# A change to a kernel

A Trainium2 kernel in raw Bass. Each change is traced through the code before it is run; then its result is given, and at the end why.

## The inputs

From the reference program:

~~~python
kernel_name = 'mk_decoder_preln_d1_seqx_r4_86ef7a'
~~~

The reference program's inputs, by name, type and shape:

~~~text
x: float32 [16, 128, 1024]
ctx_4096: float32 [16, 128, 1024]
L0_attn_weight_qkv: float32 [6144, 1024]
L0_attn_weight_proj: float32 [1024, 4096]
L0_xattn_Wq: float32 [1024, 1024]
L0_xattn_bq: float32 [1024]
L0_xattn_Wk: float32 [1024, 1024]
L0_xattn_bk: float32 [1024]
L0_xattn_Wv: float32 [1024, 1024]
L0_xattn_bv: float32 [1024]
L0_xattn_interference: float32 [16, 4, 4]
L0_xattn_amp: float32 [1]
L0_xattn_Wo: float32 [1024, 1024]
L0_xattn_bo: float32 [1024]
L0_ffn_U_top: float32 [1024, 64]
L0_ffn_S_top: float32 [64]
L0_ffn_Vh_top: float32 [64, 1024]
L0_ffn_U_tail: float32 [1024, 960]
L0_ffn_S_tail: float32 [960]
L0_ffn_Vh_tail: float32 [960, 1024]
L0_ffn_U_tail_r: float32 [1024, 4]
L0_ffn_S_tail_r: float32 [4]
L0_ffn_Vh_tail_r: float32 [4, 1024]
L0_ffn_alpha: float32 [64]
L0_ffn_beta: float32 [64]
L0_ffn_D: float32 [4]
L0_ffn_R: float32 [4, 4]
L0_ffn_bias: float32 [1024]
~~~

## The kernel

This version passes the check below. Parts that the changes do not touch are left out, as marked.

~~~python
import numpy as np
import concourse.bass as bass
from concourse import mybir
from contextlib import ExitStack
F32 = mybir.dt.float32
F32R = mybir.dt.float32r
ALU = mybir.AluOpType
ACT = mybir.ActivationFunctionType
AX = mybir.AxisListType
P = 128
D = 1024
KC = D // P
HALF = 512
TOKENS = 2048
TILES = 4
BT = TILES * P
BLOCKS = TOKENS // BT
EPS = 1e-5
MASKED = -1e30
SEQ = 16
KVH = 8
QPG = 4
HD = 128
SELF_SCALE = 1.0 / HD ** 0.5
QW = 32
QUADS = P // QW
CH = D // P
SLOTS = 8
DK = 16
MS = 4
CROSS_SCALE = 1.0 / DK ** 0.5
R_TOP = 64
R_INT = 4
def f32(ap):
    return ap.bitcast(F32)
def three_passes(nc, out, parts, first=True, last=True):
    for i, (ah, al, bh, bl) in enumerate(parts):
        nc.tensor.matmul(out, ah, bh, start=(first and i == 0), stop=False)
        nc.tensor.matmul(out, ah, bl, start=False, stop=False)
        ins = nc.tensor.matmul(out, al, bh, start=False, stop=(last and i == len(parts) - 1))
    return ins
def tile_of(array, index):
    return array[bass.ds(index, 1)].rearrange("a p n -> (a p) n")
def constants_phase(nc, sems, ident, causal_t, coef, bias_qkv, eps, b_nat, inter_rows, inter_all, amp_col):
    with ExitStack() as ctx:
        def sb(name, shape, dt=F32):
            return ctx.enter_context(nc.sbuf_tensor(name, shape, dt))
        def sem(name):
            return sems.enter_context(nc.semaphore(name))
# ... lines 50 to 59 left out
        bias_ps = ctx.enter_context(nc.psum_tensor("bias_ps", [P, HALF], F32))
        small_loaded = sem("set_small_loaded")
        masks_built = sem("set_masks_built")
        mix_steps = sem("set_mix_steps")
        bias_mixed = sem("set_bias_mixed")
        block = ctx.enter_context(nc.Block())
        @block.sync
        def _(sp):
            sp.dma_start(inter[:], inter_rows).then_inc(small_loaded, 16)
            sp.dma_start(amp[:], amp_col).then_inc(small_loaded, 16)
            sp.dma_start(bias_raw[:], b_nat).then_inc(small_loaded, 16)
            sp.dma_start(coef[:], inter_all).then_inc(small_loaded, 16)
# ... lines 72 to 90 left out
        def _(dve):
            nc.vector.memset(eps[:], EPS).then_inc(mix_steps, 1)
            dve.wait_ge(masks_built, 8)
            nc.vector.tensor_reduce(same_m[:], ident[:].rearrange("p (k j) -> p j k", j=MS), AX.X,
                                    ALU.add).then_inc(mix_steps, 1)
            for q in range(QUADS):
                rows = slice(q * QW, (q + 1) * QW)
                nc.vector.tensor_copy(causal_t[rows], causal[rows, rows])
            dve.wait_ge(small_loaded, 64)
            nc.vector.tensor_scalar(amp01[:], amp[:], 0.1, None, ALU.mult).then_inc(mix_steps, 1)
            dve.wait_ge(mix_steps, 3)
            for c in range(CH):
                ins = nc.vector.scalar_tensor_tensor(mix_rows[:, c], inter[:, c], amp01[:], same_m[:],
                                                     ALU.mult, ALU.add)
            ins.then_inc(mix_steps, 1)
            dve.wait_ge(mix_steps, 4)
            hd = same_hd[:].rearrange("p (h d) -> p h d", h=2)
            mv = mix[:].rearrange("p c (h j d) -> p c h j d", h=2, j=MS)
            for c in range(CH):
                for h in range(2):
                    ins = nc.vector.tensor_tensor(
                        mv[:, c, h], hd[:, h].unsqueeze(1).broadcast_to([P, MS, DK]),
                        mix_rows[:, c].unsqueeze(2).broadcast_to([P, MS, DK]), ALU.mult)
            ins.then_inc(mix_steps, 1)
            nc.vector.memset(same_i[:], 0.0).then_inc(mix_steps, 1)
            dve.wait_ge(mix_steps, 6)
            for i in range(MS):
                ins = nc.vector.memset(same_i[:, :, i, :, i], 1.0)
            ins.then_inc(mix_steps, 1)
            dve.wait_ge(mix_steps, 7)
            nc.vector.scalar_tensor_tensor(coef[:].rearrange("p c i h j -> p (c i h j)"),
                                           coef[:].rearrange("p c i h j -> p (c i h j)"), amp01[:],
# ... lines 123 to 127 left out
        def _(pe):
            pe.wait_ge(mix_steps, 5)
            pe.wait_ge(small_loaded, 64)
            for c in range(CH):
                ins = nc.tensor.matmul(bias_ps[:, c * 3:c * 3 + 3], mix[:, c], bias_raw[:, c],
                                       start=True, stop=True)
            ins.then_inc(bias_mixed, 1)
class NormBuffers:
    GROUPS = 2 * TILES
    def __init__(self, nc, ctx, sems, tag, eps, offset=None):
        self.nc, self.eps, self.offset = nc, eps, offset
        def sb(name, shape, dt=F32):
            return ctx.enter_context(nc.sbuf_tensor(f"{tag}_{name}", shape, dt))
        def sem(name):
            return sems.enter_context(nc.semaphore(f"{tag}_{name}"))
# ... lines 143 to 150 left out
        self.loaded = [sem(f"x_loaded{t}") for t in range(TILES)]
        self.offset_added = sem("offset_added") if offset is not None else None
        self.stats_done = sem("stats_done")
        self.moments_done = sem("moments_done")
# ... lines 155 to 173 left out
    def deviations(self, act, b):
        act.wait_ge(self.moments_done, b * TILES + TILES)
        self.nc.scalar.activation(self.std[:], self.mv[:, :, 1], ACT.Sqrt, bias=self.eps[:]
                                  ).then_inc(self.std_done, 1)
    def normalise(self, dve, b):
        nc = self.nc
        dve.wait_ge(self.std_done, b + 1)
        nc.vector.reciprocal(self.rstd[:], self.std[:]).then_inc(self.rstd_done, 1)
        dve.wait_ge(self.rstd_done, b + 1)
        for t in range(TILES):
            nc.vector.tensor_scalar(self.x[:, t], self.x[:, t], self.mv[:, t, 0:1], self.rstd[:, t:t + 1],
                                    ALU.subtract, ALU.mult).then_inc(self.normal, 1)
    def turn(self, pe, b, r, ident, bank):
        t, half = r // 2, r % 2
        pe.wait_ge(self.normal, b * TILES + (t + 1))
        for k in range(4):
            ins = self.nc.tensor.transpose(bank[:, k * P:(k + 1) * P],
                                           self.x[:, t, (4 * half + k) * P:(4 * half + k + 1) * P], ident[:])
        ins.then_inc(self.turned, 1)
    def part(self, a, r):
        t, half = r // 2, r % 2
        return a[:, 4 * half:4 * half + 4, t * P:(t + 1) * P]
    def high(self, act, b, r, bank):
        act.wait_ge(self.turned, b * self.GROUPS + (r + 1))
        self.nc.scalar.activation(self.part(self.xh, r), bank[:].rearrange("p (k n) -> p k n", k=4), ACT.Copy
                                  ).then_inc(self.hi_done, 1)
    def low(self, dve, b, r, bank):
        dve.wait_ge(self.hi_done, b * self.GROUPS + (r + 1))
        self.nc.vector.tensor_tensor(self.part(self.xl, r), bank[:].rearrange("p (k n) -> p k n", k=4),
                                     f32(self.part(self.xh, r)), ALU.subtract).then_inc(self.lo_done, 1)
class Step:
    def __init__(self, b, g, par, proj=True, attn=True, nxt=True, next_g=None, cross=False, norm=False,
                 steady=True):
        self.b, self.g, self.par = b, g, par
        self.n = b * 8 + g
        self.m = self.n + (-1)
        self.proj, self.attn = proj, attn
        self.nxt = nxt
        self.next_g = g + 1 if next_g is None else next_g
        self.cross = cross
        self.norm = norm
        self.steady = steady
        self.attn_g = 7 if cross else g + (-1)
        self.attn_b = b + (-1) if cross else b
def pipeline(eng, first_block, step):
    def inner(b, steady):
        with eng.Fori(0, 3) as i:
            step(Step(b, i * 2 + 1, 1, steady=steady))
            step(Step(b, i * 2 + 2, 0, steady=steady))
    first_block()
    step(Step(0, 0, 0, attn=False, steady=False))
    with eng.Fori(0, BLOCKS - 1) as b:
        inner(b, True)
        step(Step(b, 7, 1, next_g=0, norm=True))
        step(Step(b + 1, 0, 0, cross=True))
    b = BLOCKS - 1
    inner(b, False)
    step(Step(b, 7, 1, nxt=False, steady=False))
    step(Step(b, 8, 0, proj=False, nxt=False, steady=False))
def self_attention_phase(nc, sems, ident, causal_t, coef, eps, x_rows, wqkv, wproj, w_turned, w_folded_hi, w_folded_lo, x1):
    U = 2 + QPG
    PR = TILES * 2
    with ExitStack() as ctx:
        def sb(name, shape, dt=F32):
            return ctx.enter_context(nc.sbuf_tensor(name, shape, dt))
        def bank(name):
            return ctx.enter_context(nc.psum_tensor(name, [P, HALF], F32))
        def sem(name):
            return sems.enter_context(nc.semaphore(name))
        ln = NormBuffers(nc, ctx, sems, "sa_ln", eps)
        acc = sb("sa_acc", [P, TILES, D])
        wraw = sb("sa_wraw", [P, 3, D])
        wh = sb("sa_wh", [P, 3, D], F32R)
        wl = sb("sa_wl", [P, 3, D], F32R)
        praw = sb("sa_praw", [P, QPG, D])
        ph = sb("sa_ph", [P, QPG, D], F32R)
        pl = sb("sa_pl", [P, QPG, D], F32R)
        kT = sb("sa_kT", [P, 2, BT])
        qT = sb("sa_qT", [P, 2, QPG, BT])
        vT = sb("sa_vT", [P, BT])
        vh = sb("sa_vh", [P, 2, TILES, HD], F32R)
        vl = sb("sa_vl", [P, 2, TILES, HD], F32R)
        BLK = TILES * QPG
        masked = sb("sa_masked", [P, BLK, QW])
        probs = sb("sa_probs", [P, BLK, QW])
        probsT = masked
        diagh = sb("sa_diagh", [P, BLK, QUADS, QW], F32R)
        diagl = sb("sa_diagl", [P, BLK, QUADS, QW], F32R)
        top = sb("sa_top", [P, BLK])
        total = sb("sa_total", [P, BLK])
        inv = sb("sa_inv", [P, BLK])
        oh = sb("sa_oh", [P, 2, QPG * P], F32R)
        ol = sb("sa_ol", [P, 2, QPG * P], F32R)
        raw = sb("sa_raw", [P, D])
        term = sb("sa_term", [P, HALF])
        foldh = sb("sa_foldh", [P, D], F32R)
        foldl = sb("sa_foldl", [P, D], F32R)
        mixed = f32(foldl[:])
        u_ps = [bank(f"sa_u{i}") for i in range(2)]
        pr_ps = [bank(f"sa_pr{i}") for i in range(2)]
        s_ps, v_ps = bank("sa_s"), bank("sa_vt")
        o_ps = [bank(f"sa_o{i}") for i in range(2)]
        turn_ps = [s_ps, o_ps[0], o_ps[1], v_ps]
        wraw_loaded = [sem(f"sa_wraw_loaded{i}") for i in range(3)]
        praw_loaded = [sem(f"sa_praw_loaded{i}") for i in range(QPG)]
        acc_loaded = [sem(f"sa_acc_loaded{t}") for t in range(TILES)]
        x1_stored = [sem(f"sa_x1_stored{t}") for t in range(TILES)]
        w_hi = sem("sa_w_hi")
        w_split = sem("sa_w_split")
        p_hi = sem("sa_p_hi")
        p_split = sem("sa_p_split")
        u_done = sem("sa_u_done")
        u_copied = sem("sa_u_copied")
        v_turned = sem("sa_v_turned")
        v_hi = sem("sa_v_hi")
        v_copied = sem("sa_v_copied")
        s_done = sem("sa_s_done")
        s_masked = sem("sa_s_masked")
        s_shifted = sem("sa_s_shifted")
        exp_done = sem("sa_exp_done")
        soft_steps = sem("sa_soft_steps")
        TURNED, TOPPED, SUMMED, INVERTED, SCALED, SPREAD = range(1, 7)
        diag_hi = sem("sa_diag_hi")
        diag_ready = sem("sa_diag_ready")
        diag_zeroed = sem("sa_diag_zeroed")
        o_done = sem("sa_o_done")
        o_hi = sem("sa_o_hi")
        o_split = sem("sa_o_split")
        pr_done = sem("sa_pr_done")
        pr_free = sem("sa_pr_free")
        raw_loaded = sem("sa_raw_loaded")
        mix_steps = sem("sa_mix_steps")
        fold_hi = sem("sa_fold_hi")
        fold_split = sem("sa_fold_split")
        fold_stored = sem("sa_fold_stored")
        HEAD_MIXES = 2 * MS - 1
        MIXES = 2 * HEAD_MIXES
        block = ctx.enter_context(nc.Block())
        @block.sync
        def _(sp):
            def weights(g, n, u):
                sp.wait_ge(w_split, n * U + (u + 1))
                sp.dma_start(wraw[:, u % 3], tile_of(wqkv, g * U + u)).then_inc(wraw_loaded[u % 3], 16)
            def load_x(b):
                for t in range(TILES):
                    sp.dma_start(ln.x[:, t], tile_of(x_rows, b * TILES + t)).then_inc(ln.loaded[t], 16)
            def load_acc(b):
                for t in range(TILES):
                    sp.dma_start(acc[:, t], tile_of(x_rows, b * TILES + t)).then_inc(acc_loaded[t], 16)
            def first_block():
                load_x(0)
                for u in range(U):
                    weights(0, 0, u)
            def step(s):
                if s.steady:
                    sp.wait_ge(mix_steps, s.m * MIXES + MIXES)
                    sp.dma_start(raw[:], tile_of(w_turned, s.m)).then_inc(raw_loaded, 16)
                if s.proj and s.attn:
                    for u in range(4, U):
                        weights(s.g, s.n, u)
                if s.proj:
                    for h in range(QPG):
                        sp.wait_ge(p_split, s.n * QPG + (h + 1))
                        sp.dma_start(praw[:, h], tile_of(wproj, s.g * QPG + h)).then_inc(praw_loaded[h], 16)
                if s.norm:
                    sp.wait_ge(ln.turned, s.b * ln.GROUPS + ln.GROUPS)
                    load_x(s.b + 1)
                if s.nxt:
                    for u in range(4):
                        weights(s.next_g, s.n + 1, u)
                if s.steady:
                    sp.wait_ge(fold_split, s.m + 1)
                    sp.dma_start(tile_of(w_folded_hi, s.m), f32(foldh[:])).then_inc(fold_stored, 16)
                    sp.dma_start(tile_of(w_folded_lo, s.m), f32(foldl[:])).then_inc(fold_stored, 16)
                if s.proj and not s.attn:
                    load_acc(0)
                if s.cross or not s.proj:
                    for t in range(TILES):
                        sp.wait_ge(pr_free, s.m * PR + (2 * t + 4))
                        sp.dma_start(tile_of(x1, s.attn_b * TILES + t), acc[:, t]).then_inc(x1_stored[t], 16)
                if s.cross:
                    for t in range(TILES):
                        sp.wait_ge(x1_stored[t], s.b * 16)
                        sp.dma_start(acc[:, t], tile_of(x_rows, s.b * TILES + t)).then_inc(acc_loaded[t], 16)
            pipeline(sp, first_block, step)
            for t in range(TILES):
                sp.wait_ge(x1_stored[t], 16 * BLOCKS)
            sp.wait_ge(fold_stored, 32 * (3 * CH + 1))
        @block.gpsimd
        def _(pool):
            pool.sem_inc(w_split, 3)
            pool.sem_inc(p_split, QPG)
            pool.sem_inc(mix_steps, MIXES)
            nc.gpsimd.memset(f32(diagh[:]), 0.0).then_inc(diag_zeroed, 1)
            nc.gpsimd.memset(f32(diagl[:]), 0.0).then_inc(diag_zeroed, 1)
            def weights(n, u):
                pool.wait_ge(w_hi, n * U + (u + 1))
                nc.gpsimd.tensor_tensor(wl[:, u % 3], wraw[:, u % 3], f32(wh[:, u % 3]), ALU.subtract
                                        ).then_inc(w_split, 1)
            def first_block():
                for u in range(3):
                    weights(0, u)
            def mix_rows(s, h, terms):
                if not s.steady:
                    return
                done = s.m * MIXES + (MIXES + h * HEAD_MIXES)
                if h == 0 and 0 in terms:
                    pool.wait_ge(raw_loaded, s.m * 16 + 16)
                    pool.wait_ge(fold_stored, s.m * 32 + 32)
                chunk = coef[:, 7:8] if s.cross else coef[:, bass.ds(s.attn_g, 1)]
                chunk = chunk.rearrange("p a i h j -> p (a i) h j")
                rows = mixed.rearrange("p (k h n) -> p h k n", h=2, n=P // 2)[:, h]
                in_rows = raw[:].rearrange("p (k h i d) -> p h i k d", h=2, i=MS, d=DK)[:, h]
                for i in terms:
                    if i > 1 or (i == 1 and h):
                        pool.wait_ge(mix_steps, done + (2 * i - 1))
                    out_rows = rows if i == 0 else term[:].rearrange("p (k n) -> p k n", k=KC)
                    nc.gpsimd.tensor_tensor(
                        out_rows.rearrange("p k (j d) -> p k j d", j=MS),
                        in_rows[:, i].unsqueeze(2).broadcast_to([P, KC, MS, DK]),
                        chunk[:, i, h].unsqueeze(1).unsqueeze(3).broadcast_to([P, KC, MS, DK]), ALU.mult
                    ).then_inc(mix_steps, 1)
                    if i > 0:
                        pool.wait_ge(mix_steps, done + 2 * i)
                        nc.gpsimd.tensor_tensor(rows, rows, term[:].rearrange("p (k n) -> p k n", k=KC), ALU.add
                                                ).then_inc(mix_steps, 1)
            def fold_low(s):
                if not s.steady:
                    return
                pool.wait_ge(fold_hi, s.m + 1)
                nc.gpsimd.tensor_tensor(foldl[:], mixed, f32(foldh[:]), ALU.subtract).then_inc(fold_split, 1)
            def step(s):
                def out_weights(hs):
                    if not s.attn:
                        return
                    for h in hs:
                        pool.wait_ge(p_hi, s.m * QPG + (h + 1))
                        nc.gpsimd.tensor_tensor(pl[:, h], praw[:, h], f32(ph[:, h]), ALU.subtract
                                                ).then_inc(p_split, 1)
                def low_probs():
                    if not s.attn:
                        return
                    pool.wait_ge(diag_zeroed, 2)
                    for q in range(QUADS):
                        rows = slice(q * QW, (q + 1) * QW)
                        pool.wait_ge(diag_hi, s.m * QUADS + (q + 1))
                        if q > 0:
                            pool.wait_ge(diag_ready, s.m * QUADS + q)
                        nc.gpsimd.tensor_tensor(diagl[rows, :, q], probsT[rows], f32(diagh[rows, :, q]), ALU.subtract
                                                ).then_inc(diag_ready, 1)
                    pool.wait_ge(diag_ready, s.m * QUADS + QUADS)
                mix_rows(s, 0, [0, 1, 2])
                low_probs()
                if s.proj:
                    weights(s.n, 3)
                out_weights(range(QPG))
                if s.proj:
                    weights(s.n, 4)
                    mix_rows(s, 0, [3])
                    mix_rows(s, 1, [0, 1])
                    weights(s.n, 5)
                    mix_rows(s, 1, [2, 3])
                if s.nxt:
                    weights(s.n + 1, 0)
                    fold_low(s)
                    weights(s.n + 1, 1)
                    weights(s.n + 1, 2)
            pipeline(pool, first_block, step)
        @block.tensor
        def _(pe):
            pe.sem_inc(pr_done, 1)
            pe.sem_inc(o_done, 1)
            def turn_groups(b, rs):
                for r in rs:
                    if r >= 4:
                        pe.wait_ge(ln.lo_done, b * ln.GROUPS + (r - 3))
                    ln.turn(pe, b, r, ident, turn_ps[r % 4])
            def first_block():
                turn_groups(0, range(8))
            def step(s):
                n, m, mp = s.n, s.m, 1 - s.par
                def unit(u):
                    if not s.proj:
                        return
                    if u == 0:
                        pe.wait_ge(ln.lo_done, s.b * ln.GROUPS + ln.GROUPS)
                    pe.wait_ge(w_split, n * U + (u + 4))
                    pe.wait_ge(u_copied, n * U + (u + 1))
                    three_passes(nc, u_ps[u % 2][:],
                                 [(wh[:, u % 3, k * P:(k + 1) * P], wl[:, u % 3, k * P:(k + 1) * P],
                                   ln.xh[:, k], ln.xl[:, k]) for k in range(KC)]).then_inc(u_done, 1)
                def turn_v():
                    if not s.proj:
                        return
                    pe.wait_ge(u_copied, n * U + 4)
                    pe.wait_ge(v_copied, n + 1)
                    for t in range(TILES):
                        ins = nc.tensor.transpose(v_ps[:, t * P:(t + 1) * P], vT[:, t * P:(t + 1) * P], ident[:])
                    ins.then_inc(v_turned, 1)
                def scores():
                    if not s.attn:
                        return
                    pe.wait_ge(u_copied, n * U + 2)
                    if s.cross:
                        pe.wait_ge(ln.lo_done, s.b * ln.GROUPS + 5)
                    pe.wait_ge(s_masked, m + 1)
                    for t in range(TILES):
                        for q in range(QUADS):
                            rows = slice(q * QW, (q + 1) * QW)
                            cols = slice(t * P + q * QW, t * P + (q + 1) * QW)
                            ins = nc.tensor.matmul(s_ps[rows, t * P:(t + 1) * P], kT[:, mp, cols], qT[:, mp, :, cols],
                                                   start=True, stop=True)
                    ins.then_inc(s_done, 1)
                def mix_values(t):
                    if not s.attn:
                        return
                    if t == 0:
                        pe.wait_ge(v_copied, n + 1)
                        pe.wait_ge(diag_ready, m * QUADS + QUADS)
                    pe.wait_ge(o_split, m * TILES + (t + 1))
                    heads = slice(t * QPG, (t + 1) * QPG)
                    three_passes(nc, o_ps[t % 2][:],
                                 [(vh[:, mp, t], vl[:, mp, t], diagh[:, heads].rearrange("p h q n -> p (h q n)"),
                                   diagl[:, heads].rearrange("p h q n -> p (h q n)"))]).then_inc(o_done, 1)
                def project(t):
                    if not s.attn:
                        return
                    if t == 0:
                        pe.wait_ge(p_split, m * QPG + 2 * QPG)
                    pe.wait_ge(o_split, m * TILES + (t + 3))
                    for half in range(2):
                        pe.wait_ge(pr_free, m * PR + (2 * t + half + 1))
                        cols = slice(half * HALF, (half + 1) * HALF)
                        ins = three_passes(nc, pr_ps[half][:],
                                           [(oh[:, t % 2, h * P:(h + 1) * P], ol[:, t % 2, h * P:(h + 1) * P],
                                             ph[:, h, cols], pl[:, h, cols]) for h in range(QPG)])
                        ins.then_inc(pr_done, 1)
                scores()
                unit(0)
                unit(1)
                unit(2)
                turn_v()
                mix_values(0)
                unit(3)
                mix_values(1)
                project(0)
                unit(4)
                mix_values(2)
                project(1)
                mix_values(3)
                unit(5)
                if s.norm:
                    pe.wait_ge(o_split, m * TILES + (TILES + 2))
                    pe.wait_ge(v_copied, n + 2)
                    turn_groups(s.b + 1, range(4))
                project(2)
                project(3)
                if s.norm:
                    turn_groups(s.b + 1, range(4, 8))
            pipeline(pe, first_block, step)
        @block.scalar
        def _(act):
            act.sem_inc(u_copied, 2)
            act.sem_inc(fold_stored, 32)
            def weights(n, u):
                act.wait_ge(wraw_loaded[u % 3], n * 32 + (16 * (u // 3) + 16))
                nc.scalar.activation(wh[:, u % 3], wraw[:, u % 3], ACT.Copy).then_inc(w_hi, 1)
            def first_block():
                for u in range(3):
                    weights(0, u)
                ln.deviations(act, 0)
                for r in range(8):
                    ln.high(act, 0, r, turn_ps[r % 4])
            def step(s):
                n, m = s.n, s.m
                dst = [kT[:, s.par], vT[:]] + [qT[:, s.par, h] for h in range(QPG)]
                def copy_unit(u):
                    if not s.proj:
                        return
                    act.wait_ge(u_done, n * U + (u + 1))
                    nc.scalar.activation(dst[u], u_ps[u % 2][:], ACT.Copy).then_inc(u_copied, 1)
                    if u < 3:
                        weights(n, u + 3)
                    elif s.nxt:
                        weights(n + 1, u - 3)
                def copy_v():
                    if not s.proj:
                        return
                    act.wait_ge(v_turned, n + 1)
                    nc.scalar.activation(vh[:, s.par].rearrange("p t d -> p (t d)"), v_ps[:], ACT.Copy
                                         ).then_inc(v_hi, 1)
                def high_fold():
                    if not s.steady:
                        return
                    act.wait_ge(mix_steps, m * MIXES + 2 * MIXES)
                    act.wait_ge(fold_stored, m * 32 + 32)
                    nc.scalar.activation(foldh[:], mixed, ACT.Copy).then_inc(fold_hi, 1)
                def out_weights(hs):
                    if not s.attn:
                        return
                    act.wait_ge(pr_done, m * PR + 1)
                    for h in hs:
                        act.wait_ge(praw_loaded[h], n * 16)
                        nc.scalar.activation(ph[:, h], praw[:, h], ACT.Copy).then_inc(p_hi, 1)
                def exps():
                    if not s.attn:
                        return
                    act.wait_ge(s_shifted, m + 1)
                    nc.scalar.activation(probs[:], probs[:], ACT.Exp, scale=SELF_SCALE).then_inc(exp_done, 1)
                def high_o(t):
                    if not s.attn:
                        return
                    act.wait_ge(o_done, m * TILES + (t + 2))
                    nc.scalar.activation(oh[:, t % 2], o_ps[t % 2][:], ACT.Copy).then_inc(o_hi, 1)
                def spread_probs():
                    if not s.attn:
                        return
                    act.wait_ge(diag_zeroed, 2)
                    act.wait_ge(o_done, m * TILES + 1)
                    act.wait_ge(soft_steps, m * SPREAD + SPREAD)
                    for q in range(QUADS):
                        rows = slice(q * QW, (q + 1) * QW)
                        nc.scalar.activation(diagh[rows, :, q], probsT[rows], ACT.Copy).then_inc(diag_hi, 1)
                exps()
                out_weights([0, 1])
                copy_unit(0)
                out_weights([2])
                spread_probs()
                out_weights([3])
                copy_unit(1)
                copy_unit(2)
                copy_v()
                high_o(0)
                copy_unit(3)
                high_o(1)
                copy_unit(4)
                high_fold()
                if s.norm:
                    ln.deviations(act, s.b + 1)
                high_o(2)
                high_o(3)
                copy_unit(5)
                if s.norm:
                    for r in range(8):
# ... lines 618 to 620 left out
        def _(dve):
# ... lines 622 to 625 left out
            def first_block():
                ln.moments(dve, 0)
                ln.normalise(dve, 0)
                for r in range(8):
                    ln.low(dve, 0, r, turn_ps[r % 4])
            def step(s):
                m = s.m
                def low_v():
                    if not s.proj:
                        return
                    dve.wait_ge(v_hi, s.n + 1)
                    nc.vector.tensor_tensor(vl[:, s.par].rearrange("p t d -> p (t d)"), v_ps[:],
                                            f32(vh[:, s.par]).rearrange("p t d -> p (t d)"), ALU.subtract
                                            ).then_inc(v_copied, 1)
# ... lines 640 to 667 left out
                def low_o(t):
                    dve.wait_ge(o_hi, m * TILES + (t + 1))
                    nc.vector.tensor_tensor(ol[:, t % 2], o_ps[t % 2][:], f32(oh[:, t % 2]), ALU.subtract
                                            ).then_inc(o_split, 1)
                def add_projected(t):
                    dve.wait_ge(acc_loaded[t], s.attn_b * 16 + 16)
                    for half in range(2):
                        dve.wait_ge(pr_done, m * PR + (2 * t + half + 2))
                        part = acc[:, t, half * HALF:(half + 1) * HALF]
                        nc.vector.tensor_tensor(part, pr_ps[half][:], part, ALU.add).then_inc(pr_free, 1)
                def next_moments(t):
                    if s.norm:
                        ln.moments(dve, s.b + 1, [t])
# ... lines 681 to 702 left out
class CrossStep:
    def __init__(self, n):
        self.n, self.m = n, n - 1
        self.b, self.g = n // CH, n % CH
        self.proj = n < BLOCKS * CH
        self.attn = n > 0
        self.attn_b, self.attn_g = self.m // CH, self.m % CH
        self.next = n + 1 < BLOCKS * CH
        self.next_g = (self.g + 1) % CH
        self.more = self.proj and self.b < BLOCKS - 1
        self.first = self.g == 0 and self.proj
        self.closing = self.attn and self.attn_g == CH - 1
        self.last = self.g == CH - 1 and self.more
def cross_attention_phase(nc, sems, ident, bias_qkv, eps, x1, ctxT, w_folded_hi, w_folded_lo, wo, k_parts, q_parts,
                          x2):
    PR = TILES * 2
    U = 3
    WHICH = [1, 0, 2]
    PAIRS = SLOTS // 2
    PC = P // PAIRS
    PARTS = 3
    KSTACK = 16 * PARTS * 2
    QSTACK = 16 * PARTS
    STEPS = [CrossStep(n) for n in range(BLOCKS * CH + 1)]
    TURNS = [0, 2, 4, 6, 1, 3, 5, 7]
    EARLY = 2
    DP = 32
    SH = SLOTS // 2
    VW = 2 * (DK + DP)
    with ExitStack() as ctx:
        def sb(name, shape, dt=F32):
            return ctx.enter_context(nc.sbuf_tensor(name, shape, dt))
        def psum(name, cols=HALF):
            return ctx.enter_context(nc.psum_tensor(name, [P, cols], F32))
        def sem(name):
            return sems.enter_context(nc.semaphore(name))
# ... lines 739 to 806 left out
        def pr_bank(t, half):
            return o_ps if (t, half) == (TILES - 1, 1) else x_ps
        def raw_context(b, k):
            return craw[:] if b else acc[:, k // 2, (k % 2) * HALF:(k % 2 + 1) * HALF]
        def turn_bank(i, b):
            if b and i < EARLY:
                return o_ps
            return [x_ps, o_ps][i % 2]
        @block.sync
        def _(sp):
            def weights(u, g):
                first = CH * WHICH[u]
                sp.dma_start(f32(wh[:, u]), tile_of(w_folded_hi, g + first)).then_inc(w_loaded[u], 16)
                sp.dma_start(f32(wl[:, u]), tile_of(w_folded_lo, g + first)).then_inc(w_loaded[u], 16)
            def next_weights(s, u):
                if s.next:
                    sp.wait_ge(u_done, s.n * U + (u + 1))
                    weights(u, s.next_g)
            def load(b, dst, sem_of_tile, ts):
                for t in ts:
                    sp.dma_start(dst[:, t], tile_of(x1_by_i, b * TILES + t)).then_inc(sem_of_tile[t], 16)
            def load_context(b, k):
                if b:
                    sp.wait_ge(c_split, b * KC + k)
                sp.dma_start(raw_context(b, k), tile_of(ctxT, b * KC + k)).then_inc(c_loaded[k], 16)
            def stack_keys(a, part):
                by_slot = part.rearrange("(r w d) n -> w d r n", w=2, d=DK)
                for w in range(2):
                    rows = slice(a * PC + w * DK, a * PC + (w + 1) * DK)
                    sp.dma_start(f32(kstack[rows, :, w]), by_slot[w]).then_inc(k_stacked, 16)
            def stack_queries(a, part):
                sp.dma_start(f32(qstack[a * PC:(a + 1) * PC]), part.rearrange("(r p) n -> p r n", p=PC)
                             ).then_inc(q_stacked, 16)
            def store_x2(s, t):
                sp.wait_ge(x_free, s.m * PR + (2 * t + 3))
                sp.dma_start(tile_of(x2, s.attn_b * TILES + t), acc[:, t]).then_inc(x2_stored[t], 16)
            def load_acc(b, t):
                sp.wait_ge(x2_stored[t], b * 16)
                load(b, acc, acc_loaded, [t])
# ... lines 846 to 853 left out
            for s in STEPS:
                after_closing = s.n > CH and s.g == 1
                if s.attn and s.proj:
                    next_weights(STEPS[s.m], 2)
                if after_closing:
# ... lines 859 to 861 left out
                if not s.attn:
                    sp.wait_ge(c_split, KC)
                    load(0, acc, acc_loaded, range(TILES))
                if s.proj:
                    sp.wait_ge(ow_split, s.n + 1)
                    sp.dma_start(owraw[:], tile_of(wo, s.g)).then_inc(owraw_loaded, 16)
# ... lines 868 to 876 left out
                    if s.attn:
                        sp.wait_ge(s_done, s.m * TILES + TILES)
                    else:
                        sp.wait_ge(cleared, 1)
                    sp.wait_ge(k_hi_stored, s.n * 16 + 16)
# ... lines 882 to 898 left out
                if s.closing:
                    if s.proj:
                        store_x2(s, 0)
                        store_x2(s, 1)
                        load_acc(s.b, 0)
                        store_x2(s, 2)
                    else:
                        for t in range(TILES):
                            store_x2(s, t)
# ... lines 908 to 914 left out
            def out_weights(s):
                if not s.attn:
                    return
                pool.wait_ge(ow_hi, s.m + 1)
                nc.gpsimd.tensor_tensor(owl[:], owraw[:], f32(owh[:]), ALU.subtract).then_inc(ow_split, 1)
            def context_low(b, k):
                pool.wait_ge(c_hi, b * KC + (k + 1))
                nc.gpsimd.tensor_tensor(cl[:, b % 2, k], raw_context(b, k), f32(ch[:, b % 2, k]), ALU.subtract
                                        ).then_inc(c_split, 1)
            def normal_probs(s, t):
                if not s.attn:
                    return
                for half in range(2):
                    pool.wait_ge(inv_done, (s.m * TILES + t) * 2 + (half + 1))
                    js = slice(half * SH, (half + 1) * SH)
                    nc.gpsimd.tensor_tensor(probs[:, t % 2, js], probs[:, t % 2, js],
                                            inv[:, t % 2, js].unsqueeze(2).broadcast_to([P, SH, P]), ALU.mult
                                            ).then_inc(probs_ready, 1)
# ... lines 933 to 942 left out
        def _(pe):
# ... lines 944 to 959 left out
            def step(s):
                n, m = s.n, s.m
                def pieces(*numbers):
                    for i in numbers if s.proj else ():
                        u, k = i // KC, i % KC
                        if k == 0:
# ... lines 966 to 971 left out
                        if u == 1:
                            bh, bl = ln.xh[:, k], ln.xl[:, k]
                        else:
                            bh, bl = ch[:, s.b % 2, k], cl[:, s.b % 2, k]
                        ins = three_passes(nc, u_ps[(n * U + u) % 2][:],
# ... lines 977 to 980 left out
                def turn_now(*numbers):
                    for i in numbers if s.first else ():
                        turn_x(s.b, i, m)
                def turn_early(i):
                    if s.last:
                        turn_x(s.b + 1, i, m)
                def turn_v():
                    if not s.attn:
                        return
                    pe.wait_ge(u_free, n * U + 2)
                    pe.wait_ge(probsT_ready, m * TILES + 1)
                    for t in range(TILES):
                        ins = nc.tensor.transpose(t_ps[:, t * P:(t + 1) * P], vT[:, t * P:(t + 1) * P], ident[:])
                    ins.then_inc(v_turned, 1)
                def scores(t):
                    if not s.attn:
                        return
                    if t == 0:
                        pe.wait_ge(k_stacked, n * KSTACK)
                        pe.wait_ge(q_stacked, n * QSTACK)
                    pe.wait_ge(exp_done, (m * TILES + t) * 2 + 2)
                    for r in range(PAIRS):
                        ins = nc.tensor.matmul(s_ps[:, r * 2 * P:(r + 1) * 2 * P], qstack[:, r, t * P:(t + 1) * P],
                                               kstack[:, r, :, t * P:(t + 1) * P], start=True, stop=True)
                    ins.then_inc(s_done, 1)
                def turn_probs(t):
                    if not s.attn:
                        return
                    if t == 0:
                        pe.wait_ge(v_placed, n)
                    pe.wait_ge(probs_ready, (m * TILES + t) * 2 + 2)
                    pe.wait_ge(probsT_ready, m * TILES + (t + 1))
                    for j in range(SLOTS):
                        ins = nc.tensor.transpose(t_ps[:, j * P:(j + 1) * P], probs[:, t % 2, j], ident[:])
                    ins.then_inc(probs_turned, 1)
# ... lines 1016 to 1033 left out
                def project(t, half):
                    if not s.attn:
                        return
                    if t == 0 and half == 0:
                        pe.wait_ge(ow_split, m + 2)
                    if half == 0:
                        pe.wait_ge(o_split, m * TILES + (t + 2))
                    if (t, half) != (TILES - 1, 1):
                        pe.wait_ge(x_free, m * PR + (2 * t + half + 1))
                    cols = slice(half * HALF, (half + 1) * HALF)
                    three_passes(nc, pr_bank(t, half)[:], [(oh[:, t % 2], ol[:, t % 2], owh[:, cols], owl[:, cols])]
                                 ).then_inc(pr_done, 1)
# ... lines 1046 to 1102 left out
        def _(act):
            act.sem_inc(probsT_ready, 1)
            act.sem_inc(exp_done, 2)
            def context_high(b, k):
                act.wait_ge(c_loaded[k], b * 16 + 16)
                nc.scalar.activation(ch[:, b % 2, k], raw_context(b, k), ACT.Copy).then_inc(c_hi, 1)
            def high_x(b, i):
                act.wait_ge(ln.turned, b * ln.GROUPS + (i + 1))
                nc.scalar.activation(ln.part(ln.xh, TURNS[i]), turn_bank(i, b)[:].rearrange("p (k n) -> p k n", k=4),
                                     ACT.Copy).then_inc(ln.hi_done, 1)
            def step(s):
                n, m = s.n, s.m
                def high_unit(u, dst, hi_stored, lo_stored):
                    if not s.proj:
                        return
                    if s.attn:
                        act.wait_ge(hi_stored, n * 16)
                        act.wait_ge(lo_stored, n * 16)
                    act.wait_ge(u_done, n * U + (u + 1))
                    w = WHICH[u]
                    nc.scalar.activation(dst[:], u_ps[(n * U + u) % 2][:], ACT.Identity,
                                         bias=bias_qkv[:, s.g, w:w + 1]).then_inc(u_hi, 1)
                def out_weights():
                    if not s.attn:
                        return
                    act.wait_ge(pr_done, m * PR + 1)
                    act.wait_ge(owraw_loaded, m * 16 + 16)
                    nc.scalar.activation(owh[:], owraw[:], ACT.Copy).then_inc(ow_hi, 1)
# ... lines 1131 to 1143 left out
                def copy_probs(t):
                    if not s.attn:
                        return
                    act.wait_ge(probs_turned, m * TILES + (t + 1))
                    nc.scalar.activation(probsT[:], t_ps[:], ACT.Copy).then_inc(probsT_ready, 1)
                def high_o(t):
                    if not s.attn:
                        return
                    act.wait_ge(pv_done, m * TILES + (t + 1))
                    nc.scalar.activation(oh[:, t % 2], o_ps[:, 0:P], ACT.Copy).then_inc(o_hi, 1)
                def high_now(*numbers):
                    for i in numbers if s.first else ():
                        high_x(s.b, i)
                def high_early(i):
                    if s.last:
                        high_x(s.b + 1, i)
# ... lines 1160 to 1199 left out
        def _(dve):
# ... lines 1201 to 1203 left out
            def low_x(b, i):
                dve.wait_ge(ln.hi_done, b * ln.GROUPS + (i + 1))
                part = TURNS[i]
                nc.vector.tensor_tensor(ln.part(ln.xl, part), turn_bank(i, b)[:].rearrange("p (k n) -> p k n", k=4),
                                        f32(ln.part(ln.xh, part)), ALU.subtract).then_inc(ln.lo_done, 1)
            def step(s):
                n, m = s.n, s.m
                def low_unit(u, dst, hi, number):
                    if not s.proj:
                        return
                    dve.wait_ge(u_hi, n * 2 + number)
                    w = WHICH[u]
                    nc.vector.scalar_tensor_tensor(dst[:], u_ps[(n * U + u) % 2][:],
                                                   bias_qkv[:, s.g, w:w + 1], f32(hi[:]),
                                                   ALU.add, ALU.subtract).then_inc(u_free, 1)
                def copy_vT():
                    if not s.proj:
                        return
                    dve.wait_ge(u_done, n * U + 3)
                    nc.vector.tensor_scalar(vT[:], u_ps[(n * U + 2) % 2][:], bias_qkv[:, s.g, 2:3], None,
                                            ALU.add).then_inc(u_free, 1)
                def place_v():
                    if not s.attn:
                        return
                    dve.wait_ge(cleared, 2)
                    dve.wait_ge(v_turned, n)
                    nc.vector.tensor_copy(v[:].rearrange("p r (w x) -> p (r w) x", w=2)[:, :, 0:DK],
                                          t_ps[:, 0:BT].rearrange("p (s d) -> p s d", d=DK)).then_inc(v_placed, 1)
                def tops(t):
                    if not s.attn:
                        return
                    dve.wait_ge(s_done, m * TILES + (t + 1))
                    nc.vector.tensor_reduce(top[:], s_ps[:].rearrange("p (s n) -> p s n", s=SLOTS), AX.X,
                                            ALU.max).then_inc(s_top, 1)
                def sums(t, half):
                    if not s.attn:
                        return
                    i = (m * TILES + t) * 2 + half
                    js = slice(half * SH, (half + 1) * SH)
                    dve.wait_ge(exp_done, i + 3)
                    nc.vector.tensor_reduce(total[:, t % 2, js], probs[:, t % 2, js], AX.X, ALU.add
                                            ).then_inc(total_done, 1)
                def inverses(t, half):
                    if not s.attn:
                        return
                    i = (m * TILES + t) * 2 + half
                    js = slice(half * SH, (half + 1) * SH)
                    dve.wait_ge(total_done, i + 1)
                    nc.vector.reciprocal(inv[:, t % 2, js], total[:, t % 2, js]).then_inc(inv_done, 1)
                def low_o(t):
                    if not s.attn:
                        return
                    dve.wait_ge(o_hi, m * TILES + (t + 1))
                    nc.vector.tensor_tensor(ol[:, t % 2], o_ps[:, 0:P], f32(oh[:, t % 2]), ALU.subtract).then_inc(o_split, 1)
                def add_projected(t, half):
                    if not s.attn:
                        return
                    if half == 0:
                        dve.wait_ge(acc_loaded[t], s.attn_b * 16 + 16)
                    dve.wait_ge(pr_done, m * PR + (2 * t + half + 2))
                    part = acc[:, t, half * HALF:(half + 1) * HALF]
                    nc.vector.tensor_tensor(part, pr_bank(t, half)[:], part, ALU.add).then_inc(x_free, 1)
                def low_now(*numbers):
                    for i in numbers if s.first else ():
                        low_x(s.b, i)
                def low_early(i):
                    if s.last:
                        low_x(s.b + 1, i)
                def next_stats(half):
                    if s.more and 2 <= s.g < 2 + TILES:
                        t = s.g - 2
                        if half == 0:
                            dve.wait_ge(ln.loaded[t], (s.b + 1) * 16 + 16)
                            nc.vector.bn_stats(ln.stats[:, t, 0:6], ln.x[:, t, 0:HALF])
                        else:
                            nc.vector.bn_stats(ln.stats[:, t, 6:12], ln.x[:, t, HALF:D]).then_inc(ln.stats_done, 1)
                def next_moments():
                    if s.more and 2 <= s.g < 2 + TILES:
                        t = s.g - 2
                        dve.wait_ge(ln.stats_done, (s.b + 1) * TILES + (t + 1))
                        nc.vector.bn_aggr(ln.mv[:, t], ln.stats[:, t]).then_inc(ln.moments_done, 1)
                def next_inverse_deviations():
                    if s.more and s.g == 6:
                        dve.wait_ge(ln.std_done, s.b + 2)
                        nc.vector.reciprocal(ln.rstd[:], ln.std[:]).then_inc(ln.rstd_done, 1)
                def next_normal(i):
                    if s.more and s.g >= 6:
                        t = 2 * (s.g - 6) + i
                        dve.wait_ge(ln.rstd_done, s.b + 2)
                        nc.vector.tensor_scalar(ln.x[:, t], ln.x[:, t], ln.mv[:, t, 0:1], ln.rstd[:, t:t + 1],
                                                ALU.subtract, ALU.mult).then_inc(ln.normal, 1)
# ... lines 1295 to 1352 left out
def ffn_phase(nc, sems, ident, eps, x2, bo, vh, uT, s_all, alpha, beta, u_rT, vh_r, s_r, d_r, r_mat, bias,
              out):
    with ExitStack() as ctx:
        def sb(name, shape, dt=F32):
            return ctx.enter_context(nc.sbuf_tensor(name, shape, dt))
        def sem(name):
            return sems.enter_context(nc.semaphore(name))
# ... lines 1360 to 1374 left out
        banks = [ctx.enter_context(nc.psum_tensor(f"ff_ps{i}", [P, HALF], F32)) for i in range(8)]
# ... lines 1376 to 1390 left out
        DELTA, SUMMED_BIASES = 1, 6
        NWE = 2 * KC
        YB = 2 * TILES
# ... lines 1394 to 1411 left out
            def load_acc(b, t):
                sp.wait_ge(stored[t], b * 16 + 16)
                sp.dma_start(acc[:, t], tile_of(x2, b * TILES + t)).then_inc(acc_loaded[t], 16)
            def load_next_x(b, t):
                sp.wait_ge(ln.turned, b * ln.GROUPS + (2 * t + 2))
                sp.dma_start(ln.x[:, t], tile_of(x2, b * TILES + (TILES + t))).then_inc(ln.loaded[t], 16)
# ... lines 1418 to 1429 left out
        def _(pe):
# ... lines 1431 to 1436 left out
            for first in range(0, NWE, 8):
                for k in range(KC + 1):
                    if first == 0 and k < KC:
                        pe.wait_ge(u_scaled, DELTA + (k + 1))
                    for w in range(first, first + 8):
# ... lines 1442 to 1445 left out
                        if k < KC:
                            nc.tensor.matmul(banks[w % 8][:], vh_sb[:, k, ic * P:(ic + 1) * P],
                                             uT_sb[:, k, cols], start=(k == 0), stop=False)
                        else:
                            nc.tensor.matmul(banks[w % 8][:], vhr_sb[:, ic * P:(ic + 1) * P], delta[:, cols],
                                             start=False, stop=True).then_inc(we_done, 1)
            def turn(b, *rs):
                for r in rs:
                    if r >= 4:
                        pe.wait_ge(ln.lo_done, b * ln.GROUPS + (r - 3))
                    ln.turn(pe, b, r, ident, turn_ps[r % 4])
            def project(b, t):
                pe.wait_ge(ln.lo_done, b * ln.GROUPS + (2 * t + 2))
                for half in range(2):
                    use = 2 * t + half
                    pe.wait_ge(y_free, b * YB + (use + 1))
                    cols = slice(half * HALF, (half + 1) * HALF)
                    three_passes(nc, y_ps[use % 4][:],
                                 [(ln.xh[:, k, t * P:(t + 1) * P], ln.xl[:, k, t * P:(t + 1) * P],
                                   weh[:, k, cols], wel[:, k, cols]) for k in range(KC)]).then_inc(y_done, 1)
# ... lines 1466 to 1483 left out
            def high_we(w):
                act.wait_ge(we_done, w + 1)
                nc.scalar.activation(weh[:, w // 2, (w % 2) * HALF:(w % 2 + 1) * HALF], banks[w % 8][:],
                                     ACT.Copy).then_inc(we_hi, 1)
            def high(b, *rs):
                for r in rs:
                    ln.high(act, b, r, turn_ps[r % 4])
            def store(b, *ts):
                for t in ts:
                    act.wait_ge(y_free, b * YB + (2 * t + 2 + 4))
                    act.dma_start(tile_of(out, b * TILES + t), acc[:, t]).then_inc(stored[t], 16)
# ... lines 1495 to 1533 left out
            def low_we(w):
                dve.wait_ge(we_hi, w + 1)
                part = (slice(None), w // 2, slice((w % 2) * HALF, (w % 2 + 1) * HALF))
                nc.vector.tensor_tensor(wel[part], banks[w % 8][:], f32(weh[part]), ALU.subtract
                                        ).then_inc(we_split, 1)
            def low(b, *rs):
                for r in rs:
                    ln.low(dve, b, r, turn_ps[r % 4])
            def add_biases(b, *ts):
                for t in ts:
                    dve.wait_ge(acc_loaded[t], b * 16 + 16)
                    nc.vector.tensor_tensor(acc[:, t], acc[:, t], bias_sb[:], ALU.add).then_inc(acc_ready, 1)
            def add_products(b, *ts):
                for t in ts:
                    dve.wait_ge(acc_ready, b * TILES + (t + 1))
                    for half in range(2):
                        use = 2 * t + half
                        dve.wait_ge(y_done, b * YB + (use + 1))
                        part = acc[:, t, half * HALF:(half + 1) * HALF]
                        nc.vector.tensor_tensor(part, y_ps[use % 4][:], part, ALU.add).then_inc(y_free, 1)
# ... lines 1554 to 1577 left out
def decoder_layer(nc, a, out):
    x1 = nc.dram_tensor("x1", (TOKENS // P, P, D), F32, kind="Internal").ap()
    x2 = nc.dram_tensor("x2", (TOKENS // P, P, D), F32, kind="Internal").ap()
    w_folded_hi = nc.dram_tensor("w_folded_hi", (3 * CH, P, D), F32, kind="Internal").ap()
    w_folded_lo = nc.dram_tensor("w_folded_lo", (3 * CH, P, D), F32, kind="Internal").ap()
    k_parts = nc.dram_tensor("k_parts", (2, P, BT), F32, kind="Internal").ap()
    q_parts = nc.dram_tensor("q_parts", (2, P, BT), F32, kind="Internal").ap()
    with ExitStack() as sems, ExitStack() as ctx:
        def sb(name, shape, stack=ctx):
            return stack.enter_context(nc.sbuf_tensor(name, shape, F32))
# ... lines 1588 to 1633 left out
def kernel(**inputs):
    import concourse.bacc as bacc
    from concourse.bass_utils import run_bass_kernel_spmd
    given = layouts({name: np.asarray(a) for name, a in inputs.items()})
    nc = bacc.Bacc("TRN2", target_bir_lowering=False, num_devices=1, dynamic_dma_scratch_size=1024)
    aps = {name: nc.dram_tensor(f"in_{name}", a.shape, F32, kind="ExternalInput").ap()
           for name, a in given.items()}
    out = nc.dram_tensor("out_x", (TOKENS // P, P, D), F32, kind="ExternalOutput").ap()
    decoder_layer(nc, aps, out)
    r = run_bass_kernel_spmd(nc, [{f"in_{name}": a for name, a in given.items()}], core_ids=[0])
    return r.results[0]["out_x"].reshape(SEQ, TOKENS // SEQ, D)
~~~

## The check

Each version is built for the chip and then run in the instruction-level simulator with its race detector on. The run must end, and the outputs must be finite and agree with the reference within bounds. A version can fail by a data race, a semaphore race, a deadlock, NaN or inf, wrong values, a read of memory that it has not written, or a refusal by the build. The simulator fills memory that was never written with NaN and refuses most reads of bytes that still belong to an earlier tile.

## Change 1, to the kernel above

~~~diff
--- before.py
+++ after.py
@@ -414,6 +414,9 @@
                     if not s.attn:
                         return
                     pool.wait_ge(diag_zeroed, 2)
+                    pool.wait_ge(w_split, s.n * U + (6 if s.proj else 3))
+                    if s.steady:
+                        pool.wait_ge(mix_steps, s.m * MIXES + (MIXES + 5))
                     for q in range(QUADS):
                         rows = slice(q * QW, (q + 1) * QW)
                         pool.wait_ge(diag_hi, s.m * QUADS + (q + 1))
~~~

### Trace

1. The diff has one hunk, in `low_probs()` on the gpsimd queue of `self_attention_phase`. After `pool.wait_ge(diag_zeroed, 2)` it adds `pool.wait_ge(w_split, s.n * U + (6 if s.proj else 3))`, and, when `s.steady`, `pool.wait_ge(mix_steps, s.m * MIXES + (MIXES + 5))`. Only semaphores `w_split` and `mix_steps` are touched; no buffer, bank or shape changes.

2. Who increments `w_split`? `pool.sem_inc(w_split, 3)` at the start, then one per `weights(n, u)` on the same gpsimd queue. `first_block()` issues `weights(0, 0..2)`, so 6 is reached before step 0. U = 2 + QPG = 6.

3. Value available at `low_probs` of step n. Step n issues `weights(n,3)`, `weights(n,4)`, `weights(n,5)`, then `weights(n+1,0..2)` if `nxt`. Before step n the total is 3 + 3 + 6n = 6n + 6. The wait in step n with proj is 6n + 6. All these increments come from instructions ahead on the queue, so the target is attainable: n=1 gives 12 against 3+3+6=12; n=15 gives 96 against 96.

4. First step: `Step(0, 0, 0, attn=False, steady=False)` returns from `low_probs` at `if not s.attn`, before the new waits. Nothing there.

5. Last steps. BLOCKS = 2048/512 = 4. `Step(3, 7, 1, nxt=False)` is n = 31: entry total 6*31+6 = 192, wait 192. It issues units 3, 4, 5 only, giving 195. `Step(3, 8, 0, proj=False, nxt=False)` has n = 32: wait 32*6+3 = 195. It equals the total exactly.

6. `mix_steps` count: HEAD_MIXES = 2*4-1 = 7, MIXES = 14. The initial `sem_inc` is 14. `mix_rows(s, 0, [0,1,2])` runs right before `low_probs()`: i=0 gives 1, i=1 gives 2, i=2 gives 2, total 5. For m=0 the value is 14+5 = 19, and the wait is 0*14+14+5 = 19. For head 0 with [3] 2 more, head 1 gives 7: 14 per steady step.

7. Do steady steps run for every m that the formula assumes? Block 0 through 2: n=1..7, then cross n=8 with m=7, and so on to n=24 with m=23. Default `steady=True` covers `Step(b,7,...)` and the cross step. So m = 0..23 are consecutive, and entry value at m is 14+14m. At m=23 the wait is 336+5 = 341; entry 336 plus 5 = 341. From b=3, `steady` is False and the wait is omitted. In loops, `s.m` is an expression on the register, the same as in the existing waits.

8. Can the new stop close a cycle with other engines? The waits require completion of earlier gpsimd instructions. Those are `weights(n, 2)`'s subtraction, waiting on `w_hi`, and the mix additions, waiting on `raw_loaded` and `fold_stored`. Their own waits are already passed when the queue reaches the new line, since the queue is in order. Nothing after the new line is needed for an already issued tensor_tensor to complete, so no cycle arises.

9. Semaphore race: could a different increment meet the wait? `w_split` and `mix_steps` are incremented, in the printed lines, only by gpsimd. At the wait, every instruction counted is before it and later ones are behind it, so the value cannot exceed the target. For `w_split` the wait needs exactly all increments so far: unambiguous. The Trainium skill's GPSIMD page says that consecutive Pool instructions are no barrier between the Q7 cores, and waiting on the producers' completion semaphore is its prescribed form; here the full counts are awaited.

10. Does later code depend on the absence of such a wait? `mix_rows(s, 0, [3])` waits `done + 5`, the same value 5 over the base; it is already met. `out_weights` waits on `p_hi`, and `pe` waits `w_split >= n*U + (u+4)`, up to n*6+9 for u=5, unchanged. The sync queue waits on `mix_steps >= s.m*MIXES + MIXES`, also unchanged. No values or addresses change.

11. Names: `U` is defined in the enclosing phase, `w_split` and `mix_steps` are closure variables there, and `s.proj`, `s.steady` are Python booleans, so the conditional is resolved at build time.

12. Weighing: the riskiest new access is the final-step `w_split` wait of 195, closed by `Step(3, 7)` issuing `weights(s.n, 3)`, `4` and `5` over an entry total of 192. Every target equals the amount issued before it. The forecast is that the version runs to the end with unchanged results.

Verdict before the run: it passes the check (chance of passing: 96 in 100).

### Result

The version passed the check. It also gave the right result on a Trainium2 chip.

## Why change 1 passed

A near version deadlocked:

~~~text
DeadlockException: Deadlock detected!
simulate(): machine quiescent with 11 timeline(s) still parked — deadlock:
  The program has branches, so an instruction said to be still to come may never run.
  Core 0: PL is stuck at I-1760 (EventSemaphore, just before kernel.py:425): sa_w_split (Sem132) is 195 and must be >= 198. Everything found on this core that adds to it has run; PL I-1757 (TensorTensor, kernel.py:371) is the last in program order.
  Core 0: DVE is stuck at I-6399 (TensorTensor, kernel.py:673): sa_o_hi (Sem149) is 124 and must be >= 125. ACT I-5606 (Activation, kernel.py:590) would add 1, but ACT is stuck at it; 3 more instructions would add to it.
[cut]
~~~

From that version to this one:

~~~diff
--- before.py
+++ after.py
@@ -415,5 +415,5 @@
                         return
                     pool.wait_ge(diag_zeroed, 2)
-                    pool.wait_ge(w_split, s.n * U + 6)
+                    pool.wait_ge(w_split, s.n * U + (6 if s.proj else 3))
                     if s.steady:
                         pool.wait_ge(mix_steps, s.m * MIXES + (MIXES + 5))
~~~

The change adds only waits, so the risk is a target that the queue itself can never reach. Both awaited semaphores are raised, in the printed lines, only by gpsimd, and every increment counted lies ahead of the wait. The tight place is the tail, `Step(b, 8, 0, proj=False, nxt=False, steady=False)` with n = 32. Before it, `pool.sem_inc(w_split, 3)`, three from `first_block()` and six for each of the steps 0 to 30 give 192. Step 31 has `nxt=False`, so it adds only units 3, 4 and 5: 195. The line `s.n * U + (6 if s.proj else 3)` asks for 32*6 + 3 = 195 there, and 6n + 6 in every earlier step that has attention, which equals the count on entry.

The near version asked for `s.n * U + 6`, which is 198 in the tail. Its message reads `sa_w_split (Sem132) is 195 and must be >= 198`, with everything that adds to it already run. The DVE wait on `sa_o_hi` likely follows from that stop. The `mix_steps` wait asks for 14m + 19, which `mix_rows(s, 0, [0, 1, 2])` reaches just before; in the tail `if s.steady:` removes it. The rule, a wait needs at least its target in increments not behind it, comes from the code and the message.

The trace in hindsight. The forecast was right. Step 5 decided it: 192 on entry to step 31, 195 at n = 32, against a target of 195. The message confirms that 195. Steps 6 and 7 recount correctly: 19 at m = 0 and 341 at m = 23. Step 9 is right that "the value cannot exceed the target": 6n + 6 (195 in the tail) and 14m + 19 equal all increments issued before the wait. Step 11 is right as well: `pipeline` passes True or False throughout. Some lines are left out, and step 9 limits itself to the printed ones.

To carry over. When a wait with a per-step target is added to a queue that raises the same semaphore, count the increments issued before it in the peeled last steps, where flags such as `nxt=False` and `proj=False` drop some of them.
